# A change to a kernel

A Trainium2 kernel in raw Bass. Each change is traced through the code before it is run; then its result is given, and at the end why.

## The inputs

From the reference program:

~~~python
kernel_name = 'mk_audio_tower_d2_tok_audfeat512_r4_5506f5'
~~~

The reference program's inputs, by name, type and shape:

~~~text
x: float32 [64, 375, 128]
L0_tok_g1: float32 [128]
L0_tok_b1: float32 [128]
L0_tok_Wq: float32 [4, 128, 128]
L0_tok_bq: float32 [4, 128]
L0_tok_Wk: float32 [4, 128, 128]
L0_tok_bk: float32 [4, 128]
L0_tok_Wv: float32 [4, 128, 128]
L0_tok_bv: float32 [4, 128]
L0_tok_Wo: float32 [512, 128]
L0_tok_bo: float32 [128]
L0_tok_g2: float32 [128]
L0_tok_b2: float32 [128]
L0_tok_Wf: float32 [128, 128]
L0_tok_bf: float32 [128]
L0_attn_W: float32 [128, 128]
L0_attn_b: float32 [128]
L0_ffn_Ins_tk: float32 [1, 16, 128]
L0_ffn_gate_w: float32 [128, 8]
L0_ffn_expert_w: float32 [8, 128, 128]
L0_ffn_expert_b: float32 [8, 128]
L0_ffn_gamma_w: float32 [8, 128]
L0_ffn_beta_w: float32 [8, 128, 128]
L0_ffn_rmod_w: float32 [128, 8]
L1_ffn_Wg: float32 [128, 8]
L1_ffn_W1: float32 [8, 128, 256]
L1_ffn_b1: float32 [8, 256]
L1_ffn_W2: float32 [8, 256, 128]
L1_ffn_b2: float32 [8, 128]
~~~

## The kernel

This version passes the check below. Parts that the changes do not touch are left out, as marked.

~~~python
from contextlib import ExitStack
import concourse.bass as bass
from concourse import mybir
F32 = mybir.dt.float32
ALU = mybir.AluOpType
ACT = mybir.ActivationFunctionType
AX = mybir.AxisListType
EPS = 1e-5
LOWEST = -3e38
TAKEN = 3e38
CHOSEN = -2e38
SHIFT = 64.0
def is_live(b, n):
    return not isinstance(b, int) or 0 <= b < n
def wait(eng, sem, value):
    if not isinstance(value, int) or value > 0:
        eng.wait_ge(sem, value)
def wait_apart(eng, sem, value, met):
    if isinstance(value, int):
        eng.wait_ge(sem, value)
    else:
        register = eng.to_reg(value)
        eng.wait_ge(met, 1)
        eng.wait_ge(sem, register)
# ... lines 25 to 37 left out
def audio_tower(nc, x, tab_fwd_cos, tab_fwd_sin, tab_inv_cos, tab_inv_sin,
# ... lines 39 to 41 left out
    N, S, D = x.shape
# ... lines 43 to 45 left out
    C = 2
    P = (T + C - 1) // C
# ... lines 48 to 50 left out
    E = gate_w.shape[1]
# ... lines 52 to 68 left out
    with ExitStack() as ctx:
        def sb(name, shape, dt=F32):
            return ctx.enter_context(nc.sbuf_tensor(name, shape, dt))
        def sem(name):
            return ctx.enter_context(nc.semaphore(name))
        bank = [ctx.enter_context(nc.psum_tensor(f"bank{i}", [128, 512], F32)) for i in range(8)]
        h = sb("h", [P, N, C, D])
        wide = sb("wide", [128, 64 * 256])
        narrow = sb("narrow", [128, 5600])
# ... lines 78 to 85 left out
        wx = sb("wx", [D, E, D])
        gatew = sb("gatew", [D, E])
        wg = sb("wg", [D, E])
        w1 = sb("w1", [D, E, F])
        w2 = sb("w2", [D, E, FC, D])
        cols = sb("cols", [D, 4 + 2 * H])
        b1col = sb("b1col", [D, E, FC])
        b2col = sb("b2col", [D, E])
        g1row = sb("g1row", [P, D])
        bfrow = sb("bfrow", [P, D])
        barow = sb("barow", [P, D])
        crow = sb("crow", [P, D])
        rgrow = sb("rgrow", [P, E])
        bmod = sb("bmod", [C * E, C, D])
# ... lines 100 to 105 stand in the diff
        gates = sb("gates", [P, C, N * E])
        slots = sb("slots", [P, C, N * E])
        taken = {}
        def carve(tensor, start=0):
            taken[0] = start
            def piece(parts, *shape):
                size = 1
                for s in shape:
                    size *= s
                at = taken[0]
                taken[0] = at + size
                assert at + size <= tensor.shape[1], (at + size, tensor.shape)
                ap = tensor[0:parts, at:at + size]
                names = "abcd"[:len(shape)]
                if len(shape) == 1:
                    return ap
                return ap.rearrange(f"p ({' '.join(names)}) -> p {' '.join(names)}",
                                    **{k: s for k, s in zip(names[1:], shape[1:])})
            return piece
        block = ctx.enter_context(nc.Block())
        w_prep = sem("w_prep")
        w_main = sem("w_main")
        w_zero = sem("w_zero")
        w_eb = sem("w_eb")
        c_set = sem("c_set")
        c_set2 = sem("c_set2")
        p_mm = sem("p_mm")
        p_cp = sem("p_cp")
        a_in = [sem(f"a_in{i}") for i in range(2)]
        (a_bn, a_mv, a_ve, a_rstd, a_xn, a_res0, a_res, a_T, a_xT, a_Q, a_Qe, a_K, a_Ke, a_V, a_Ve,
         a_S, a_mx, a_sub, a_exp, a_sum, a_rcp, a_An, a_AT, a_ATe, a_AV, a_y) = [
            sem(s) for s in ("a_bn a_mv a_ve a_rstd a_xn a_res0 a_res a_T a_xT a_Q a_Qe a_K a_Ke a_V a_Ve "
                             "a_S a_mx a_sub a_exp a_sum a_rcp a_An a_AT a_ATe a_AV a_y").split()]
        (b_bn, b_mv, b_ve, b_rstd, b_yn, b_T, b_ynT, b_H, b_h, b_bn2, b_mv2, b_ve2, b_rstd2, b_x, b_res,
# ... lines 140 to 145 stand in the diff
            sem(s) for s in ("c_G c_I c_h c_bn c_mv c_ve c_rstd c_x c_T c_xT c_L c_lg c_m8 c_sel c_mr c_sub "
                             "c_exp c_sum c_rcp c_cu c_c c_CT c_cT c_B c_hb c_E c_stt c_act c_add1 c_add2 "
                             "c_out").split()]
        (d_bn, d_mv, d_ve, d_rstd, d_x, d_T, d_xT, d_G, d_E, d_O, d_rcp, d_h, d_bn2, d_mv2, d_ve2, d_rstd2,
         d_x2, d_T2, d_xT2, d_L, d_mx, d_sub, d_exp, d_sum, d_rcp2, d_S) = [
            sem(s) for s in ("d_bn d_mv d_ve d_rstd d_x d_T d_xT d_G d_E d_O d_rcp d_h d_bn2 d_mv2 d_ve2 "
                             "d_rstd2 d_x2 d_T2 d_xT2 d_L d_mx d_sub d_exp d_sum d_rcp2 d_S").split()]
        (t_mm, t_cp, t_top, t_mr, t_mask, t_scan, t_id0, t_id, t_mm2, t_slot, t_set) = [
            sem(s) for s in "t_mm t_cp t_top t_mr t_mask t_scan t_id0 t_id t_mm2 t_slot t_set".split()]
        (e_bn, e_mv, e_ve, e_rstd, e_x, e_P, e_PG, e_X, e_xe, e_PT, e_PTe, e_H, e_hm, e_V, e_v, e_VT, e_vt,
         e_O, e_o) = [
            sem(s) for s in ("e_bn e_mv e_ve e_rstd e_x e_P e_PG e_X e_xe e_PT e_PTe e_H e_hm e_V e_v e_VT "
                             "e_vt e_O e_o").split()]
        e_out = [sem(f"e_out{i}") for i in range(2)]
        piece = carve(wide, 11376)
# ... lines 161 to 179 left out
        piece = carve(wide)
# ... lines 181 to 190 left out
        piece = carve(narrow)
        A_st = [piece(128, 3, 6) for _ in range(2)]
        A_mv = [piece(128, 3, 2) for _ in range(2)]
        A_ve = [piece(128, 3) for _ in range(2)]
        A_rstd = [piece(128, 3) for _ in range(2)]
        A_mx = [piece(P, C, H) for _ in range(2)]
        A_sm = [piece(P, C, H) for _ in range(2)]
# ... lines 198 to 205 stand in the diff
        B_rstd2 = [piece(P, C) for _ in range(2)]
        B_pw = [piece(NF, 1) for _ in range(2)]
        B_yn = [piece(P, C, D) for _ in range(2)]
        B_ynT = [piece(D, TP) for _ in range(2)]
        B_h = [piece(P, C, D) for _ in range(2)]
# ... lines 211 to 215 left out
        piece = carve(narrow)
# ... lines 217 to 222 left out
        piece = carve(narrow)
        C_st = [piece(P, C, 6) for _ in range(2)]
        C_mv = [piece(P, C, 2) for _ in range(2)]
        C_ve = [piece(P, C) for _ in range(2)]
        C_rstd = [piece(P, C) for _ in range(2)]
        C_lg = [piece(P, C, E + 6) for _ in range(2)]
        C_m8 = [piece(P, C, 8) for _ in range(2)]
        C_sel = [piece(P, C, 8) for _ in range(2)]
        C_mr = [piece(P, C, E + 6) for _ in range(2)]
        C_ex = [piece(P, C, E) for _ in range(2)]
        C_sm = [piece(P, C) for _ in range(2)]
        C_rc = [piece(P, C) for _ in range(2)]
# ... lines 235 to 237 left out
        C_h = [piece(P, C, D) for _ in range(4)]
        C_x = [piece(P, C, D) for _ in range(2)]
        C_xT = [piece(D, TP) for _ in range(4)]
        C_t = piece(P, C, E // 2, D)
        C_u = piece(P, C, 2, D)
# ... lines 243 to 254 stand in the diff
        D_rc2 = [piece(P, C) for _ in range(2)]
        D_lg = [piece(P, C, E) for _ in range(2)]
        D_x = [piece(P, C, D + 1) for _ in range(4)]
        D_xT = [piece(D, TP) for _ in range(2)]
        D_E = [piece(P, C, TP) for _ in range(2)]
        D_x2 = [piece(P, C, D) for _ in range(2)]
# ... lines 261 to 263 left out
        piece = carve(narrow)
# ... lines 265 to 270 left out
        piece = carve(wide)
# ... lines 272 to 274 left out
        piece = carve(narrow)
        E_st = [piece(P, C, 6) for _ in range(2)]
        E_mv = [piece(P, C, 2) for _ in range(2)]
        E_ve = [piece(P, C) for _ in range(2)]
        E_rstd = [piece(P, C) for _ in range(2)]
# ... lines 280 to 287 left out
        def _(sp):
# ... lines 289 to 293 left out
            for dst, src in prep:
                sp.dma_start(dst, src, allow_slow_non_contiguous=True).then_inc(w_prep, 16)
# ... lines 296 to 308 left out
            for dst, src in main:
                sp.dma_start(dst, src, allow_slow_non_contiguous=True).then_inc(w_main, 16)
# ... lines 311 to 313 left out
            def load(t, r):
# ... lines 315 to 317 left out
                wait(sp, a_xn, t - 1)
                if isinstance(t, int) and t < 2:
                    sp.wait_ge(c_set, 1)
# ... lines 321 to 338 left out
        def _(pool):
# ... lines 340 to 345 stand in the diff
            nc.gpsimd.memset(inssel, 0.0)
            nc.gpsimd.memset(ninv, 1.0 / NI)
            for s in range(2):
                nc.gpsimd.memset(A_mv[s], 1.0)
            nc.gpsimd.iota(slotno[:, :], [[1, K]], base=0, channel_multiplier=0,
                           allow_small_or_imprecise_dtypes=True)
            nc.gpsimd.memset(ident[:, :], 0.0).then_inc(c_set, 1)
            pool.wait_ge(c_set, 2)
            nc.gpsimd.affine_select(out=ident[:, :], in_=ident[:, :], compare_op=ALU.not_equal, fill=1.0, base=0,
# ... lines 355 to 370 stand in the diff
                        pool.wait_ge(p_cp, 5)
                    nc.gpsimd.tensor_tensor(h[:, t], A_xn[s][0:P, 1:3, :],
                                            g1row[:, :].unsqueeze(1).broadcast_to([P, C, D]),
                                            ALU.mult).then_inc(a_res0, 1)
                    wait_apart(pool, a_res0, t + 1, c_set)
                    nc.gpsimd.tensor_tensor(h[:, t], h[:, t], crow[:, :].unsqueeze(1).broadcast_to([P, C, D]),
                                            ALU.add).then_inc(a_res, 1)
                b = t - 3
                if is_live(b, N):
                    s = (r - 3) % 2
                    pool.wait_ge(a_rcp, b + 1)
                    for c in range(C):
                        nc.gpsimd.tensor_tensor(A_A[s][c], A_A[s][c],
                                                A_rc[s][:, c, :].unsqueeze(2).broadcast_to([P, H, KV]),
                                                ALU.mult).then_inc(a_An, 1)
            walk(pool, N, LEAD, U, TAIL, phase_a)
# ... lines 387 to 397 stand in the diff
                    wait_apart(pool, b_x, b + 1, c_set)
                    nc.gpsimd.tensor_tensor(h[:, b], B_h[s], B_x[s], ALU.add).then_inc(b_res, 1)
                b = t - 5
                if is_live(b, N):
                    s = (r - 5) % 2
                    wait_apart(pool, b_pw, b + 1, c_set)
# ... lines 404 to 406 left out
            def phase_c(t, r):
# ... lines 408 to 414 stand in the diff
                    wait(pool, c_out, b)
                    half = E // 4
                    nc.gpsimd.tensor_tensor(C_u, C_t[:, :, 0:half, :], C_t[:, :, half:, :], ALU.add)\
                        .then_inc(c_add1, 1)
                    pool.wait_ge(c_add1, b + 1)
                    nc.gpsimd.tensor_tensor(C_u[:, :, 0, :], C_u[:, :, 0, :], C_u[:, :, 1, :], ALU.add)\
                        .then_inc(c_add2, 1)
            walk(pool, N, LEAD, U, TAIL, phase_c)
# ... lines 423 to 438 stand in the diff
                        gate = gates[:, c, E * t:E * t + E] if isinstance(t, int) else gates[:, c, bass.ds(t * E, E)]
                        nc.gpsimd.tensor_tensor(E_PG[0][:, c], E_P[s][:, c],
                                                gate.unsqueeze(2).broadcast_to([P, E, K]),
                                                ALU.mult).then_inc(e_PG, 1)
            walk(pool, N, LEADE, UE, 0, phase_e)
        @block.tensor
        def _(pe):
            mm, tr = nc.tensor.matmul, nc.tensor.transpose
            pe.wait_ge(c_set, 4)
# ... lines 448 to 468 left out
            def phase_a(t, r):
# ... lines 470 to 499 left out
                if is_live(b, N):
                    s = (r - 1) % 2
                    pe.wait_ge(a_xn, b + 1)
# ... lines 503 to 650 left out
            def phase_d(t, r):
# ... lines 652 to 684 left out
                if is_live(b, N):
                    s = (r - 1) % 2
                    pe.wait_ge(d_x, b + 1)
# ... lines 688 to 690 left out
                    last.then_inc(d_T, 1)
                b = t - 4
                if is_live(b, N):
                    s = (r - 4) % 2
                    pe.wait_ge(d_x2, b + 1)
# ... lines 696 to 698 left out
                    last.then_inc(d_T2, 1)
# ... lines 700 to 718 left out
            def phase_e(t, r):
# ... lines 720 to 754 left out
                if is_live(b, N):
                    s = (r - 1) % 2
                    pe.wait_ge(e_x, b + 1)
# ... lines 758 to 788 left out
            walk(pe, N, LEADE, UE, TAILE, phase_e)
# ... lines 790 to 795 stand in the diff
                b = t - 3
                if is_live(b, N):
                    s = (r - 3) % 2
                    for c in range(C):
                        act.wait_ge(a_sub, 2 * b + c + 1)
                        fn(A_A[s][c], A_A[s][c], ACT.Exp, scale=SCALE).then_inc(a_exp, 1)
                b = t - 1
                if is_live(b, N):
# ... lines 804 to 806 left out
                    fn(A_xT[s], bank[0][:, 0:KV + TP], ACT.Identity, bias=cols[:, 1:2], scale=cols[:, 0:1])\
# ... lines 808 to 821 left out
            walk(act, N, LEAD, U, TAIL, phase_a)
# ... lines 823 to 828 stand in the diff
                    act.wait_ge(b_T, b + 1)
                    wait(act, b_H, b - 1)
                    fn(B_ynT[s], bank[0][:, 0:TP], ACT.Identity, bias=cols[:, 3:4], scale=cols[:, 2:3])\
# ... lines 832 to 839 left out
                if is_live(b, N):
# ... lines 841 to 845 left out
                    fn(B_junk, bank[4][0:NF, 0:2 * D], ACT.Square, accum_out=B_pw[s]).then_inc(b_pw, 1)
            walk(act, N, LEAD, U, TAIL, phase_b)
            def phase_c(t, r):
                if isinstance(t, int) and t == 0:
                    act.wait_ge(k_cp, 7)
                if is_live(t, N):
                    s = r % 2
                    wait(act, c_I, t - 1)
                    factor = wfreq[:, t:t + 1] if isinstance(t, int) else wfreq[:, bass.ds(t, 1)]
                    fn(C_G[s], spectra[:, t], ACT.Copy, scale=factor).then_inc(c_G, 1)
# ... lines 856 to 862 left out
                if is_live(b, N):
                    s = (r - 4) % 2
                    wait(act, c_add1, b)
                    for c in range(C):
                        act.wait_ge(c_E, 4 * b + 2 * c + 2)
                        for e in range(E // 2):
                            last = fn(C_t[:, c, e, :], bank[4 + 2 * c][0:P, e * D:(e + 1) * D], ACT.Copy,
                                      scale=C_c[s][:, c, E // 2 + e:E // 2 + e + 1])
# ... lines 871 to 877 left out
                if is_live(b, N):
                    s = (r - 3) % 2
                    act.wait_ge(c_sub, b + 1)
                    fn(C_ex[s], C_ex[s], ACT.Exp).then_inc(c_exp, 1)
            walk(act, N, LEAD, U, TAIL, phase_c)
# ... lines 883 to 888 stand in the diff
                    act.wait_ge(d_G, b + 1)
# ... lines 890 to 895 stand in the diff
                    act.wait_ge(d_T, b + 1)
# ... lines 897 to 899 left out
                if is_live(b, N):
                    s = (r - 4) % 2
# ... lines 902 to 912 stand in the diff
                    act.wait_ge(t_slot, NG)
                u = t - 5
                e0 = 2 * ((r - 5) % 4)
                def gelu(k):
                    act.wait_ge(e_H, u * 2 + k + 1)
                    wait(act, e_V, u * 2 + k - 1)
                    for f in range(FC):
                        fn(E_hm[k][:, f, :], bank[3 + k][:, f * Q4 * K:(f + 1) * Q4 * K], ACT.Gelu,
                           bias=b1col[:, e0 + k, f:f + 1], scale=1.0).then_inc(e_hm, 1)
# ... lines 922 to 941 left out
        def _(dve):
            v = nc.vector
            dve.wait_ge(w_prep, 16 * 10)
            dve.wait_ge(c_set, 3)
# ... lines 946 to 957 left out
            dve.wait_ge(c_set, 4)
            v.tensor_tensor(crow[:, :], bank[3][0:P, 0:D], b1row, ALU.add).then_inc(p_cp, 1)
# ... lines 960 to 965 left out
            v.tensor_tensor(wx[:, :, :], wx[:, :, :], gamrow.unsqueeze(2).broadcast_to([D, E, D]), ALU.mult)\
                .then_inc(p_cp, 1)
            dve.wait_ge(w_eb, 32)
# ... lines 969 to 979 stand in the diff
                    last = v.bn_aggr(mv[0:m, c, :], st[0:m, c, :])
                last.then_inc(s_mv, 1)
            def normalise(b, src, dst, mv, rstd, s_rstd, s_x):
                dve.wait_ge(s_rstd, b + 1)
                for c in range(len(src)):
                    m = src[c].shape[0]
                    last = v.tensor_scalar(dst[c], src[c], mv[0:m, c, 0:1], rstd[0:m, c:c + 1],
                                           ALU.subtract, ALU.mult)
                last.then_inc(s_x, 1)
            def chunks(ap):
                return [ap[:, c, :] for c in range(C)]
            def phase_a(t, r):
                if isinstance(t, int) and t == 0:
                    dve.wait_ge(w_main, 16 * 23)
                if is_live(t, N):
# ... lines 995 to 1001 stand in the diff
                    for i in range(2):
                        dve.wait_ge(a_Q, 2 * b + i + 1)
                        wait(dve, a_S, 2 * (b - 1))
                        v.tensor_tensor(A_QT[s][:, 2 * i:2 * i + 2, :],
# ... lines 1006 to 1011 stand in the diff
                    score = [bank[5 + c][0:P, :].rearrange("p (h k) -> p h k", h=H) for c in range(C)]
                    for c in range(C):
                        dve.wait_ge(a_S, 2 * b + c + 1)
                        v.tensor_reduce(A_mx[s][:, c, :], score[c], AX.X, ALU.max).then_inc(a_mx, 1)
                    for c in range(C):
                        dve.wait_ge(a_mx, 2 * b + c + 1)
                        wait(dve, a_AT, 2 * b + c - 3)
                        v.tensor_tensor(A_A[s][c], score[c], A_mx[s][:, c, :].unsqueeze(2).broadcast_to([P, H, KV]),
                                        ALU.subtract).then_inc(a_sub, 1)
                if is_live(t, N):
# ... lines 1022 to 1024 left out
                    normalise(t, src, [A_xn[s][:, 0, :], A_xn[s][0:P, 1, :], A_xn[s][0:P, 2, :]],
                              A_mv[s], A_rstd[s], a_rstd, a_xn)
                b = t - 3
                if is_live(b, N):
                    for c in range(C):
                        dve.wait_ge(a_exp, 2 * b + c + 1)
                        v.tensor_reduce(A_sm[s_(r, 3)][:, c, :], A_A[s_(r, 3)][c], AX.X, ALU.add).then_inc(a_sum, 1)
                    dve.wait_ge(a_sum, 2 * b + 2)
                    wait(dve, a_An, 2 * (b - 1))
                    v.reciprocal(A_rc[s_(r, 3)], A_sm[s_(r, 3)]).then_inc(a_rcp, 1)
                b = t - 5
                if is_live(b, N):
                    dve.wait_ge(a_AV, b + 1)
                    dve.wait_ge(a_res, b + 1)
                    v.tensor_tensor(h[:, b], bank[2][0:P, 0:C * D].rearrange("p (c d) -> p c d", c=C), h[:, b],
                                    ALU.add).then_inc(a_y, 1)
                b = t - 2
                if is_live(b, N):
# ... lines 1043 to 1045 left out
                    v.tensor_tensor(A_KT[s], bank[3][:, :].rearrange("p (h k) -> p h k", h=H),
                                    cols[:, 4 + H:4 + 2 * H].unsqueeze(2).broadcast_to([D, H, KV]),
                                    ALU.add).then_inc(a_Ke, 1)
            def s_(r, k):
                return (r - k) % 2
            walk(dve, N, LEAD, U, TAIL, phase_a)
# ... lines 1052 to 1062 stand in the diff
                    wait(dve, b_T2, b - 1)
# ... lines 1064 to 1071 stand in the diff
                    dve.wait_ge(b_H, b + 1)
# ... lines 1073 to 1080 stand in the diff
                    dve.wait_ge(b_Q, b + 1)
# ... lines 1082 to 1087 stand in the diff
            dve.wait_ge(b_P, N)
            v.memset(K_sel, LOWEST)
# ... lines 1090 to 1098 left out
            v.match_replace(K_mr, K_sel, K_cr, TAKEN).then_inc(k_own, 1)
            dve.wait_ge(k_own, 1)
            v.tensor_scalar(K_w[:, 1:NF], K_mr[:, 0:ND], TAKEN, 2.0 / DELAYS, ALU.is_equal, ALU.mult).then_inc(k_cp, 1)
# ... lines 1102 to 1105 left out
            for s in range(2):
                v.memset(C_lg[s], LOWEST)
                v.memset(C_sel[s], LOWEST).then_inc(c_set2, 1)
            dve.wait_ge(c_set2, 2)
            dve.wait_ge(b_res, N)
            def phase_c(t, r):
                b = t - 2
                if is_live(b, N):
                    s = (r - 2) % 2
                    wait(dve, c_T, b - 1)
                    normalise(b, chunks(C_h[(r - 2) % 4]), chunks(C_x[s]), C_mv[s], C_rstd[s], c_rstd, c_x)
                b = t - 4
# ... lines 1118 to 1174 stand in the diff
                            if e == 0:
                                dve.wait_ge(c_E, 4 * b + 2 * c + 1)
                            else:
                                dve.wait_ge(c_stt, E * b + 2 * e + c - 1)
                            v.scalar_tensor_tensor(out=acc[:, c, :], in0=bank[3 + 2 * c][0:P, e * D:(e + 1) * D],
                                                   scalar=C_c[s][:, c, e:e + 1], in1=acc[:, c, :],
                                                   op0=ALU.mult, op1=ALU.add).then_inc(c_stt, 1)
            walk(dve, N, LEAD, U, TAIL, phase_c)
            dve.wait_ge(c_out, N)
            for s in range(4):
                last = v.memset(D_x[s][:, :, D:D + 1], 1.0)
# ... lines 1186 to 1239 stand in the diff
            v.memset(T_one, 1.0)
            for s in range(2):
# ... lines 1242 to 1253 left out
            for g in range(NG):
# ... lines 1255 to 1259 left out
                for k in range(rounds):
                    at = g * rounds + k
                    src = T_s[s] if k == 0 else T_w[s]
                    v.max(T_m8[s][0:n], src[0:n, 0:T]).then_inc(t_top, 1)
# ... lines 1264 to 1272 left out
                v.tensor_tensor_scan(T_pos[s][0:n], T_one[0:n], T_w[s][0:n, 0:T], 0.0, ALU.mult, ALU.add)\
                    .then_inc(t_scan, 1)
                dve.wait_ge(t_scan, g + 1)
                v.tensor_tensor(T_pos[s][0:n], T_pos[s][0:n], T_w[s][0:n, 0:T], ALU.mult).then_inc(t_id0, 1)
                dve.wait_ge(t_id0, g + 1)
                wait(dve, t_mm2, g - 1)
                v.tensor_scalar(T_id[s][0:n, 0:T], T_pos[s][0:n], -1.0, None, ALU.add).then_inc(t_id, 1)
# ... lines 1280 to 1282 left out
            def phase_e(t, r):
                if is_live(t, N):
# ... lines 1285 to 1291 stand in the diff
                    wait(dve, e_O, b)
# ... lines 1293 to 1298 stand in the diff
                        no = slots[:, c, E * t:E * t + E] if isinstance(t, int) else slots[:, c, bass.ds(t * E, E)]
                        v.tensor_tensor(E_P[s][:, c], slotno[:, :].unsqueeze(1).broadcast_to([P, E, K]),
                                        no.unsqueeze(2).broadcast_to([P, E, K]), ALU.is_equal).then_inc(e_P, 1)
                    normalise(t, chunks(h[:, t]), chunks(E_x[s]), E_mv[s], E_rstd[s], e_rstd, e_x)
# ... lines 1303 to 1305 left out
                def down(k):
# ... lines 1307 to 1309 left out
                    v.tensor_scalar(E_vt[qs][:, :, e0 + k, :], bank[5][:, 0:Q4 * K].rearrange("p (b k) -> p b k", b=Q4),
                                    b2col[:, e0 + k:e0 + k + 1], None, ALU.add).then_inc(e_v, 1)
# ... lines 1312 to 1314 left out
                if is_live(b, N):
                    dve.wait_ge(e_O, b + 1)
                    v.tensor_tensor(h[:, b], bank[7][0:P, 0:C * D].rearrange("p (c d) -> p c d", c=C), h[:, b],
                                    ALU.add).then_inc(e_o, 1)
# ... lines 1319 to 1348 left out
        args.append(nc.dram_tensor(name, a.shape, _mybir.dt.from_np(a.dtype), kind="ExternalInput").ap())
# ... lines 1350 to 1360 left out
~~~

## The check

Each version is built for the chip and then run in the instruction-level simulator with its race detector on. The run must end, and the outputs must be finite and agree with the reference within bounds. A version can fail by a data race, a semaphore race, a deadlock, NaN or inf, wrong values, a read of memory that it has not written, or a refusal by the build. The simulator fills memory that was never written with NaN and refuses most reads of bytes that still belong to an earlier tile. The race detector takes semaphore waits and drains, with what follows from them, as order. Queue order serves between TensorE's matmuls and transposes, except in the row-tile case below; on another engine it does not order a compute instruction's write after an earlier compute instruction's read, whatever the distance. It also counts as data races, when nothing orders them, two engines on one PSUM bank and 32-partition quadrant, reads included; two matmuls from different row tiles of one tiling mode into one bank and quadrant; and two Pool instructions in which different Q7 cores both read or both write the same 16 partitions, the cores being counted from each operand's start partition. A wait on an engine's compute instruction covers its earlier compute instructions. Most reads of SBUF or PSUM bytes last written under another tensor's name are refused, padding included.

## Change 1, to the kernel above

~~~diff
--- before.py
+++ after.py
@@ -100,6 +100,7 @@
         slotno = sb("slotno", [P, K])
         mhalf = sb("mhalf", [128, 4])
         epsilon = sb("epsilon", [128, 4])
+        nought = sb("nought", [128, 4])
         mshift = sb("mshift", [128, 1])
         power = sb("power", [NF, N])
         wfreq = sb("wfreq", [NF, N])
@@ -140,6 +141,7 @@
          b_T2, b_xT, b_Q, b_q, b_F, b_pw, b_P) = [
             sem(s) for s in ("b_bn b_mv b_ve b_rstd b_yn b_T b_ynT b_H b_h b_bn2 b_mv2 b_ve2 b_rstd2 b_x b_res "
                              "b_T2 b_xT b_Q b_q b_F b_pw b_P").split()]
+        b_sc, d_sc, d_sc2 = sem("b_sc"), sem("d_sc"), sem("d_sc2")
         k_mm, k_cp, k_own = sem("k_mm"), sem("k_cp"), sem("k_own")
         (c_G, c_I, c_h, c_bn, c_mv, c_ve, c_rstd, c_x, c_T, c_xT, c_L, c_lg, c_m8, c_sel, c_mr, c_sub, c_exp,
          c_sum, c_rcp, c_cu, c_c, c_CT, c_cT, c_B, c_hb, c_E, c_stt, c_act, c_add1, c_add2, c_out) = [
@@ -198,8 +200,8 @@
         A_rc = [piece(P, C, H) for _ in range(2)]
         B_st = [piece(P, C, 6) for _ in range(2)]
         B_mv = [piece(P, C, 2) for _ in range(2)]
-        B_ve = [piece(P, C) for _ in range(2)]
-        B_rstd = [piece(P, C) for _ in range(2)]
+        B_ve = [piece(P, 2, C) for _ in range(2)]
+        B_sc = [piece(P, 2, C) for _ in range(2)]
         B_st2 = [piece(P, C, 6) for _ in range(2)]
         B_mv2 = [piece(P, C, 2) for _ in range(2)]
         B_ve2 = [piece(P, C) for _ in range(2)]
@@ -243,12 +245,12 @@
         piece = carve(narrow)
         D_st = [piece(P, C, 6) for _ in range(2)]
         D_mv = [piece(P, C, 2) for _ in range(2)]
-        D_ve = [piece(P, C) for _ in range(2)]
-        D_rstd = [piece(P, C) for _ in range(2)]
+        D_ve = [piece(P, 2, C) for _ in range(2)]
+        D_sc = [piece(P, 2, C) for _ in range(2)]
         D_st2 = [piece(P, C, 6) for _ in range(2)]
         D_mv2 = [piece(P, C, 2) for _ in range(2)]
-        D_ve2 = [piece(P, C) for _ in range(2)]
-        D_rstd2 = [piece(P, C) for _ in range(2)]
+        D_ve2 = [piece(P, 2, C) for _ in range(2)]
+        D_sc2 = [piece(P, 2, C) for _ in range(2)]
         D_rc = [piece(P, C) for _ in range(2)]
         D_mx = [piece(P, C) for _ in range(2)]
         D_sm = [piece(P, C) for _ in range(2)]
@@ -340,6 +342,7 @@
             for s in range(2):
                 nc.gpsimd.memset(A_xq[s], 0.0)
             nc.gpsimd.memset(epsilon[:, :], EPS)
+            nc.gpsimd.memset(nought[:, :], 0.0)
             nc.gpsimd.memset(mhalf[:, :], -0.5).then_inc(c_set, 1)
             nc.gpsimd.memset(ebz, 0.0).then_inc(w_zero, 1)
             nc.gpsimd.memset(mshift[:, :], -SHIFT)
@@ -355,16 +358,25 @@
                                     pattern=[[-1, 128]], channel_multiplier=1).then_inc(c_set, 1)
             pool.wait_ge(w_prep, 16 * 10)
             nc.gpsimd.tensor_tensor(b1row, b1row, borow, ALU.add).then_inc(c_set, 1)
-            def root(b, r, var, ve, rstd, e_sem, r_sem, n_mv, freed):
+            def root(b, var, ve, rstd, e_sem, r_sem, n_mv, freed):
                 pool.wait_ge(n_mv, b + 1)
                 wait(pool, freed, b - 1)
                 nc.gpsimd.tensor_tensor(ve, var, epsilon[0:ve.shape[0], 0:ve.shape[1]], ALU.add).then_inc(e_sem, 1)
                 pool.wait_ge(e_sem, b + 1)
                 nc.gpsimd.tensor_tensor(rstd, ve, mhalf[0:ve.shape[0], 0:ve.shape[1]], ALU.pow).then_inc(r_sem, 1)
+            def root_and_bias(b, mv, ve, scale, e_sem, r_sem, s_sem, n_mv, freed):
+                pool.wait_ge(n_mv, b + 1)
+                wait(pool, freed, b - 1)
+                nc.gpsimd.tensor_tensor(ve[:, 1, :], nought[0:P, 0:C], mv[:, :, 0], ALU.subtract)
+                nc.gpsimd.tensor_tensor(ve[:, 0, :], mv[:, :, 1], epsilon[0:P, 0:C], ALU.add).then_inc(e_sem, 1)
+                pool.wait_ge(e_sem, b + 1)
+                nc.gpsimd.tensor_tensor(scale[:, 0, :], ve[:, 0, :], mhalf[0:P, 0:C], ALU.pow).then_inc(r_sem, 1)
+                pool.wait_ge(r_sem, b + 1)
+                nc.gpsimd.tensor_tensor(scale[:, 1, :], ve[:, 1, :], scale[:, 0, :], ALU.mult).then_inc(s_sem, 1)
             def phase_a(t, r):
                 if is_live(t, N):
                     s = r % 2
-                    root(t, r, A_mv[s][:, :, 1], A_ve[s], A_rstd[s], a_ve, a_rstd, a_mv, a_xn)
+                    root(t, A_mv[s][:, :, 1], A_ve[s], A_rstd[s], a_ve, a_rstd, a_mv, a_xn)
                     wait_apart(pool, a_xn, t + 1, c_set)
                     if isinstance(t, int) and t == 0:
                         pool.wait_ge(w_main, 16 * 23)
@@ -387,11 +399,11 @@
             def phase_b(t, r):
                 if is_live(t, N):
                     s = r % 2
-                    root(t, r, B_mv[s][:, :, 1], B_ve[s], B_rstd[s], b_ve, b_rstd, b_mv, b_yn)
+                    root_and_bias(t, B_mv[s], B_ve[s], B_sc[s], b_ve, b_rstd, b_sc, b_mv, b_yn)
                 b = t - 2
                 if is_live(b, N):
                     s = (r - 2) % 2
-                    root(b, r, B_mv2[s][:, :, 1], B_ve2[s], B_rstd2[s], b_ve2, b_rstd2, b_mv2, b_x)
+                    root(b, B_mv2[s][:, :, 1], B_ve2[s], B_rstd2[s], b_ve2, b_rstd2, b_mv2, b_x)
                 b = t - 3
                 if is_live(b, N):
                     s = (r - 3) % 2
@@ -408,7 +420,7 @@
                 b = t - 1
                 if is_live(b, N):
                     s = (r - 1) % 2
-                    root(b, r, C_mv[s][:, :, 1], C_ve[s], C_rstd[s], c_ve, c_rstd, c_mv, c_x)
+                    root(b, C_mv[s][:, :, 1], C_ve[s], C_rstd[s], c_ve, c_rstd, c_mv, c_x)
                 b = t - 4
                 if is_live(b, N):
                     pool.wait_ge(c_act, C * (b + 1))
@@ -423,16 +435,16 @@
             def phase_d(t, r):
                 if is_live(t, N):
                     s = r % 2
-                    root(t, r, D_mv[s][:, :, 1], D_ve[s], D_rstd[s], d_ve, d_rstd, d_mv, d_x)
-                b = t - 3
-                if is_live(b, N):
-                    s = (r - 3) % 2
-                    root(b, r, D_mv2[s][:, :, 1], D_ve2[s], D_rstd2[s], d_ve2, d_rstd2, d_mv2, d_x2)
+                    root_and_bias(t, D_mv[s], D_ve[s], D_sc[s], d_ve, d_rstd, d_sc, d_mv, d_x)
+                b = t - 3
+                if is_live(b, N):
+                    s = (r - 3) % 2
+                    root_and_bias(b, D_mv2[s], D_ve2[s], D_sc2[s], d_ve2, d_rstd2, d_sc2, d_mv2, d_x2)
             walk(pool, N, LEAD, U, TAIL, phase_d)
             def phase_e(t, r):
                 if is_live(t, N):
                     s = r % 2
-                    root(t, r, E_mv[s][:, :, 1], E_ve[s], E_rstd[s], e_ve, e_rstd, e_mv, e_x)
+                    root(t, E_mv[s][:, :, 1], E_ve[s], E_rstd[s], e_ve, e_rstd, e_mv, e_x)
                     wait_apart(pool, e_P, C * (t + 1), c_set)
                     wait(pool, e_PT, C * t)
                     for c in range(C):
@@ -790,6 +802,11 @@
         @block.scalar
         def _(act):
             fn, copy = nc.scalar.activation, nc.scalar.copy
+            def normalise(b, src, dst, scale, s_scale, s_x):
+                act.wait_ge(s_scale, b + 1)
+                for c in range(C):
+                    last = fn(dst[c], src[:, c, :], ACT.Identity, bias=scale[:, 1, c:c + 1], scale=scale[:, 0, c:c + 1])
+                last.then_inc(s_x, 1)
             def phase_a(t, r):
                 if isinstance(t, int) and t == 0:
                     act.wait_ge(w_main, 16 * 23)
@@ -823,6 +840,11 @@
             def phase_b(t, r):
                 if isinstance(t, int) and t == 0:
                     act.wait_ge(a_y, N)
+                b = t - 1
+                if is_live(b, N):
+                    s = (r - 1) % 2
+                    wait(act, b_T, b - 1)
+                    normalise(b, h[:, b], [B_yn[s][:, c, :] for c in range(C)], B_sc[s], b_sc, b_yn)
                 b = t - 1
                 if is_live(b, N):
                     s = (r - 1) % 2
@@ -883,6 +905,18 @@
             def phase_d(t, r):
                 if isinstance(t, int) and t == 0:
                     act.wait_ge(c_out, N)
+                    act.wait_ge(c_set2, 3)
+                b = t - 6
+                if is_live(b, N):
+                    s = (r - 6) % 2
+                    act.wait_ge(d_sub, b + 1)
+                    fn(D_lg[s], D_lg[s], ACT.Exp).then_inc(d_exp, 1)
+                b = t - 1
+                if is_live(b, N):
+                    s = (r - 1) % 2
+                    wait(act, d_T, b - 3)
+                    wait(act, d_O, b - 3)
+                    normalise(b, h[:, b], [D_x[(r - 1) % 4][:, c, 0:D] for c in range(C)], D_sc[s], d_sc, d_x)
                 b = t - 2
                 if is_live(b, N):
                     s = (r - 2) % 2
@@ -890,6 +924,11 @@
                     wait(act, d_O, b - 1)
                     fn(D_E[s].rearrange("p c k -> p (c k)"), bank[1][0:P, 0:C * TP], ACT.Exp,
                        bias=mshift[0:P, :]).then_inc(d_E, 1)
+                b = t - 4
+                if is_live(b, N):
+                    s = (r - 4) % 2
+                    wait(act, d_T2, b - 1)
+                    normalise(b, h[:, b], [D_x2[s][:, c, :] for c in range(C)], D_sc2[s], d_sc2, d_x2)
                 b = t - 1
                 if is_live(b, N):
                     s = (r - 1) % 2
@@ -902,11 +941,6 @@
                     act.wait_ge(d_T2, b + 1)
                     wait(act, d_L, b - 1)
                     copy(D_xT2[s], bank[3][:, 0:TP]).then_inc(d_xT2, 1)
-                b = t - 5
-                if is_live(b, N):
-                    s = (r - 5) % 2
-                    act.wait_ge(d_sub, b + 1)
-                    fn(D_lg[s], D_lg[s], ACT.Exp).then_inc(d_exp, 1)
             walk(act, N, LEAD, U, TAIL, phase_d)
             def phase_e(t, r):
                 if isinstance(t, int) and t == 0:
@@ -969,11 +1003,11 @@
             v.scalar_tensor_tensor(out=bmod[:, :, :].rearrange("p c d -> p (c d)"),
                                    in0=ebz.rearrange("p c d -> p (c d)"), scalar=gamcol,
                                    in1=bank[7][0:CE, 0:C * D], op0=ALU.mult, op1=ALU.add).then_inc(p_cp, 1)
-            def stats(b, src, st, mv, s_bn, s_mv):
+            def measure(src, st, s_bn):
                 for c in range(len(src)):
-                    m = src[c].shape[0]
-                    last = v.bn_stats(st[0:m, c, :], src[c])
+                    last = v.bn_stats(st[0:src[c].shape[0], c, :], src[c])
                 last.then_inc(s_bn, 1)
+            def condense(b, src, st, mv, s_bn, s_mv):
                 wait_apart(dve, s_bn, b + 1, c_set)
                 for c in range(len(src)):
                     m = src[c].shape[0]
@@ -995,7 +1029,7 @@
                     s = r % 2
                     src = [A_xk[s]] + chunks(A_xq[s])
                     wait_apart(dve, a_in[s], dma_count(t, s, 2, 16 * (C + 1)), c_set)
-                    stats(t, src, A_st[s], A_mv[s], a_bn, a_mv)
+                    measure(src, A_st[s], a_bn)
                 b = t - 2
                 if is_live(b, N):
                     s = (r - 2) % 2
@@ -1006,6 +1040,8 @@
                                         bank[1 + i][:, 0:2 * TP].rearrange("p (h k) -> p h k", h=2),
                                         cols[:, 4 + 2 * i:6 + 2 * i].unsqueeze(2).broadcast_to([D, 2, TP]),
                                         ALU.add).then_inc(a_Qe, 1)
+                if is_live(t, N):
+                    condense(t, src, A_st[r % 2], A_mv[r % 2], a_bn, a_mv)
                 b = t - 3
                 if is_live(b, N):
                     s = (r - 3) % 2
@@ -1052,11 +1088,6 @@
             def phase_b(t, r):
                 if isinstance(t, int) and t == 0:
                     dve.wait_ge(a_y, N)
-                b = t - 1
-                if is_live(b, N):
-                    s = (r - 1) % 2
-                    wait(dve, b_T, b - 1)
-                    normalise(b, chunks(h[:, b]), chunks(B_yn[s]), B_mv[s], B_rstd[s], b_rstd, b_yn)
                 b = t - 3
                 if is_live(b, N):
                     s = (r - 3) % 2
@@ -1064,8 +1095,7 @@
                     wait(dve, b_res, b - 1)
                     normalise(b, chunks(B_h[s]), chunks(B_x[s]), B_mv2[s], B_rstd2[s], b_rstd2, b_x)
                 if is_live(t, N):
-                    s = r % 2
-                    stats(t, chunks(h[:, t]), B_st[s], B_mv[s], b_bn, b_mv)
+                    measure(chunks(h[:, t]), B_st[r % 2], b_bn)
                 b = t - 2
                 if is_live(b, N):
                     s = (r - 2) % 2
@@ -1073,8 +1103,12 @@
                     wait(dve, b_res, b - 1)
                     v.tensor_tensor(B_h[s], bank[1][0:P, 0:C * D].rearrange("p (c d) -> p c d", c=C),
                                     bfrow[:, :].unsqueeze(1).broadcast_to([P, C, D]), ALU.add).then_inc(b_h, 1)
+                if is_live(t, N):
+                    condense(t, chunks(h[:, t]), B_st[r % 2], B_mv[r % 2], b_bn, b_mv)
+                b = t - 2
+                if is_live(b, N):
                     wait_apart(dve, b_h, b + 1, c_set)
-                    stats(b, chunks(B_h[s]), B_st2[s], B_mv2[s], b_bn2, b_mv2)
+                    measure(chunks(B_h[s]), B_st2[s], b_bn2)
                 b = t - 4
                 if is_live(b, N):
                     s = (r - 4) % 2
@@ -1082,6 +1116,10 @@
                     wait(dve, b_F, b - 1)
                     v.tensor_tensor(B_q[s], bank[3][0:P, 0:C * D].rearrange("p (c d) -> p c d", c=C),
                                     barow[:, :].unsqueeze(1).broadcast_to([P, C, D]), ALU.add).then_inc(b_q, 1)
+                b = t - 2
+                if is_live(b, N):
+                    s = (r - 2) % 2
+                    condense(b, chunks(B_h[s]), B_st2[s], B_mv2[s], b_bn2, b_mv2)
             walk(dve, N, LEAD, U, TAIL, phase_b)
             ND = NF - 1
             dve.wait_ge(k_mm, 1)
@@ -1118,57 +1156,80 @@
                 if is_live(b, N):
                     s = (r - 4) % 2
                     dve.wait_ge(c_exp, b + 1)
+                    v.tensor_reduce(C_sm[s], C_ex[s], AX.X, ALU.add).then_inc(c_sum, 1)
+                b = t - 5
+                if is_live(b, N):
+                    dve.wait_ge(c_add2, b + 1)
+                    dve.wait_ge(c_stt, E * (b + 1))
+                    v.tensor_tensor(h[:, b], C_h[(r - 5) % 4], C_u[:, :, 0, :], ALU.add).then_inc(c_out, 1)
+                b = t - 4
+                if is_live(b, N):
+                    s = (r - 4) % 2
+                    dve.wait_ge(c_sum, b + 1)
+                    v.reciprocal(C_rc[s], C_sm[s]).then_inc(c_rcp, 1)
                     dve.wait_ge(c_mr, b + 1)
-                    v.tensor_reduce(C_sm[s], C_ex[s], AX.X, ALU.add).then_inc(c_sum, 1)
-                    dve.wait_ge(c_sum, b + 1)
                     v.scalar_tensor_tensor(out=C_ex[s], in0=C_mr[s][:, :, 0:E], scalar=TAKEN, in1=C_ex[s],
                                            op0=ALU.is_equal, op1=ALU.mult).then_inc(c_cu, 1)
-                    v.reciprocal(C_rc[s], C_sm[s]).then_inc(c_rcp, 1)
+                b = t - 1
+                if is_live(b, N):
+                    dve.wait_ge(c_I, b + 1)
+                    wait(dve, c_out, b - 3)
+                    v.tensor_tensor(C_h[(r - 1) % 4], bank[0][0:P, 0:C * D].rearrange("p (c d) -> p c d", c=C),
+                                    h[:, b], ALU.add).then_inc(c_h, 1)
+                b = t - 4
+                if is_live(b, N):
+                    s = (r - 4) % 2
                     dve.wait_ge(c_rcp, b + 1)
                     dve.wait_ge(c_cu, b + 1)
                     wait(dve, c_CT, b - 1)
                     wait(dve, c_act, C * (b - 1))
                     v.tensor_tensor(C_c[s], C_ex[s], C_rc[s].unsqueeze(2).broadcast_to([P, C, E]), ALU.mult)\
                         .then_inc(c_c, 1)
-                b = t - 5
-                if is_live(b, N):
-                    dve.wait_ge(c_add2, b + 1)
-                    dve.wait_ge(c_stt, E * (b + 1))
-                    v.tensor_tensor(h[:, b], C_h[(r - 5) % 4], C_u[:, :, 0, :], ALU.add).then_inc(c_out, 1)
-                b = t - 1
-                if is_live(b, N):
-                    s = (r - 1) % 2
-                    dve.wait_ge(c_I, b + 1)
-                    wait(dve, c_out, b - 3)
-                    v.tensor_tensor(C_h[(r - 1) % 4], bank[0][0:P, 0:C * D].rearrange("p (c d) -> p c d", c=C),
-                                    h[:, b], ALU.add).then_inc(c_h, 1)
-                    wait_apart(dve, c_h, b + 1, c_set)
-                    stats(b, chunks(C_h[(r - 1) % 4]), C_st[s], C_mv[s], c_bn, c_mv)
                 b = t - 3
                 if is_live(b, N):
                     s = (r - 3) % 2
                     dve.wait_ge(c_L, b + 1)
                     v.tensor_tensor(C_lg[s][:, :, 0:E], bank[2][0:P, 0:C * E].rearrange("p (c e) -> p c e", c=C),
                                     rgrow[:, :].unsqueeze(1).broadcast_to([P, C, E]), ALU.add).then_inc(c_lg, 1)
+                b = t - 1
+                if is_live(b, N):
+                    wait_apart(dve, c_h, b + 1, c_set)
+                    measure(chunks(C_h[(r - 1) % 4]), C_st[(r - 1) % 2], c_bn)
+                b = t - 3
+                if is_live(b, N):
+                    s = (r - 3) % 2
                     wait_apart(dve, c_lg, b + 1, c_set)
                     for c in range(C):
                         last = v.max(C_m8[s][:, c, :], C_lg[s][:, c, 0:E])
                     last.then_inc(c_m8, 1)
+                b = t - 1
+                if is_live(b, N):
+                    s = (r - 1) % 2
+                    condense(b, chunks(C_h[(r - 1) % 4]), C_st[s], C_mv[s], c_bn, c_mv)
+                b = t - 3
+                if is_live(b, N):
+                    s = (r - 3) % 2
                     dve.wait_ge(c_m8, b + 1)
                     v.tensor_tensor(C_ex[s], C_lg[s][:, :, 0:E], C_m8[s][:, :, 0:1].broadcast_to([P, C, E]),
                                     ALU.subtract).then_inc(c_sub, 1)
                     v.tensor_copy(C_sel[s][:, :, 0:2], C_m8[s][:, :, 0:2]).then_inc(c_sel, 1)
-                    wait_apart(dve, c_sel, b + 1, c_set)
-                    for c in range(C):
-                        last = v.match_replace(C_mr[s][:, c, :], C_sel[s][:, c, :], C_lg[s][:, c, :], TAKEN)
-                    last.then_inc(c_mr, 1)
-                b = t - 4
-                if is_live(b, N):
-                    s = (r - 4) % 2
+                b = t - 4
+                if is_live(b, N):
                     acc = C_h[(r - 4) % 4]
                     dve.wait_ge(c_B, b + 1)
                     v.tensor_tensor(acc, bank[7][0:P, 128:128 + C * D].rearrange("p (c d) -> p c d", c=C), acc,
                                     ALU.add).then_inc(c_hb, 1)
+                b = t - 3
+                if is_live(b, N):
+                    s = (r - 3) % 2
+                    wait_apart(dve, c_sel, b + 1, c_set)
+                    for c in range(C):
+                        last = v.match_replace(C_mr[s][:, c, :], C_sel[s][:, c, :], C_lg[s][:, c, :], TAKEN)
+                    last.then_inc(c_mr, 1)
+                b = t - 4
+                if is_live(b, N):
+                    s = (r - 4) % 2
+                    acc = C_h[(r - 4) % 4]
                     dve.wait_ge(c_hb, b + 1)
                     for e in range(E // 2):
                         for c in range(C):
@@ -1186,54 +1247,60 @@
             last.then_inc(c_set2, 1)
             dve.wait_ge(c_set2, 3)
             def phase_d(t, r):
-                b = t - 1
-                if is_live(b, N):
-                    s = (r - 1) % 2
-                    wait(dve, d_T, b - 3)
-                    wait(dve, d_O, b - 3)
-                    normalise(b, chunks(h[:, b]), [D_x[(r - 1) % 4][:, c, 0:D] for c in range(C)], D_mv[s], D_rstd[s],
-                              d_rstd, d_x)
-                b = t - 4
-                if is_live(b, N):
-                    s = (r - 4) % 2
-                    wait(dve, d_T2, b - 1)
-                    normalise(b, chunks(h[:, b]), chunks(D_x2[s]), D_mv2[s], D_rstd2[s], d_rstd2, d_x2)
                 b = t - 6
                 if is_live(b, N):
                     s = (r - 6) % 2
                     dve.wait_ge(d_exp, b + 1)
                     v.tensor_reduce(D_sm[s], D_lg[s], AX.X, ALU.add).then_inc(d_sum, 1)
+                if is_live(t, N):
+                    measure(chunks(h[:, t]), D_st[r % 2], d_bn)
+                b = t - 6
+                if is_live(b, N):
+                    s = (r - 6) % 2
                     dve.wait_ge(d_sum, b + 1)
                     v.reciprocal(D_rc2[s], D_sm[s]).then_inc(d_rcp2, 1)
+                b = t - 3
+                o = bank[2][0:P, 0:C * (D + 1)].rearrange("p (c d) -> p c d", c=C)
+                if is_live(b, N):
+                    s = (r - 3) % 2
+                    dve.wait_ge(d_O, b + 1)
+                    v.reciprocal(D_rc[s], o[:, :, D]).then_inc(d_rcp, 1)
+                if is_live(t, N):
+                    condense(t, chunks(h[:, t]), D_st[r % 2], D_mv[r % 2], d_bn, d_mv)
+                if is_live(b, N):
+                    dve.wait_ge(d_rcp, b + 1)
+                    for c in range(C):
+                        last = v.scalar_tensor_tensor(out=h[:, b, c, :], in0=o[:, c, 0:D], scalar=D_rc[s][:, c:c + 1],
+                                                      in1=h[:, b, c, :], op0=ALU.mult, op1=ALU.add)
+                    last.then_inc(d_h, 1)
+                b = t - 5
+                lg = bank[4][0:P, 0:C * E].rearrange("p (c e) -> p c e", c=C)
+                if is_live(b, N):
+                    s = (r - 5) % 2
+                    dve.wait_ge(d_L, b + 1)
+                    v.tensor_reduce(D_mx[s], lg, AX.X, ALU.max).then_inc(d_mx, 1)
+                b = t - 6
+                if is_live(b, N):
+                    s = (r - 6) % 2
                     dve.wait_ge(d_rcp2, b + 1)
                     dst = gates[:, :, E * b:E * b + E] if isinstance(b, int) else gates[:, :, bass.ds(b * E, E)]
                     v.tensor_tensor(dst, D_lg[s], D_rc2[s].unsqueeze(2).broadcast_to([P, C, E]), ALU.mult)\
                         .then_inc(d_S, 1)
-                if is_live(t, N):
-                    s = r % 2
-                    stats(t, chunks(h[:, t]), D_st[s], D_mv[s], d_bn, d_mv)
-                b = t - 3
-                if is_live(b, N):
-                    s = (r - 3) % 2
-                    o = bank[2][0:P, 0:C * (D + 1)].rearrange("p (c d) -> p c d", c=C)
-                    dve.wait_ge(d_O, b + 1)
-                    v.reciprocal(D_rc[s], o[:, :, D]).then_inc(d_rcp, 1)
-                    dve.wait_ge(d_rcp, b + 1)
-                    for c in range(C):
-                        last = v.scalar_tensor_tensor(out=h[:, b, c, :], in0=o[:, c, 0:D], scalar=D_rc[s][:, c:c + 1],
-                                                      in1=h[:, b, c, :], op0=ALU.mult, op1=ALU.add)
-                    last.then_inc(d_h, 1)
+                b = t - 3
+                if is_live(b, N):
+                    s = (r - 3) % 2
                     wait_apart(dve, d_h, b + 1, c_set)
-                    stats(b, chunks(h[:, b]), D_st2[s], D_mv2[s], d_bn2, d_mv2)
+                    measure(chunks(h[:, b]), D_st2[s], d_bn2)
                 b = t - 5
                 if is_live(b, N):
                     s = (r - 5) % 2
-                    lg = bank[4][0:P, 0:C * E].rearrange("p (c e) -> p c e", c=C)
-                    dve.wait_ge(d_L, b + 1)
-                    v.tensor_reduce(D_mx[s], lg, AX.X, ALU.max).then_inc(d_mx, 1)
                     dve.wait_ge(d_mx, b + 1)
                     v.tensor_tensor(D_lg[s], lg, D_mx[s].unsqueeze(2).broadcast_to([P, C, E]),
                                     ALU.subtract).then_inc(d_sub, 1)
+                b = t - 3
+                if is_live(b, N):
+                    s = (r - 3) % 2
+                    condense(b, chunks(h[:, b]), D_st2[s], D_mv2[s], d_bn2, d_mv2)
             walk(dve, N, LEAD, U, TAIL, phase_d)
             dve.wait_ge(d_S, N)
             dve.wait_ge(d_T2, N)
@@ -1285,7 +1352,7 @@
                     s = r % 2
                     if isinstance(t, int) and t == 0:
                         dve.wait_ge(t_slot, NG)
-                    stats(t, chunks(h[:, t]), E_st[s], E_mv[s], e_bn, e_mv)
+                    measure(chunks(h[:, t]), E_st[s], e_bn)
                 b = t - 9
                 if is_live(b, N):
                     dve.wait_ge(e_VT, b + 1)
@@ -1293,6 +1360,7 @@
                     v.tensor_copy(E_v.rearrange("p n d -> p (n d)"), bank[6][0:KB, 0:NB * D]).then_inc(e_vt, 1)
                 if is_live(t, N):
                     s = r % 2
+                    condense(t, chunks(h[:, t]), E_st[s], E_mv[s], e_bn, e_mv)
                     for c in range(C):
                         wait(dve, e_X, t - 1)
                         wait(dve, e_PG, C * (t - 1))
~~~

### Trace

1. Inventory, in the diff's order.
   - A new SBUF tensor `nought` [128,4] and three semaphores `b_sc`, `d_sc`, `d_sc2`.
   - `B_ve`, `B_sc`, `D_ve`, `D_sc`, `D_ve2`, `D_sc2` become [P,2,C] in `narrow`.
   - Pool: a memset of `nought`, a new `root_and_bias`, and `root` loses `r`. Phases B and D use `root_and_bias` for `B_mv`, `D_mv`, `D_mv2`.
   - ScalarE: a new `normalise`; phase B writes `B_yn`; phase D writes `D_x` and `D_x2`; Exp on `D_lg` moves from t-5 to t-6; new wait `c_set2` 3.
   - DVE: `stats` is split into `measure` and `condense`; phases A, B, C, D, E are reordered; three `normalise` calls leave DVE (`B_yn`, `D_x`, `D_x2`), with their waits on `b_rstd`, `d_rstd`, `d_rstd2`.

2. `nought`: is it written before its first read? Pool memsets it ahead of the mhalf memset (c_set 1) and the ident memset (c_set 2), then runs `pool.wait_ge(c_set, 2)`. That wait covers the memset. All operands are SBUF fp32 starting at partition 0, so each Q7 core stays in its own 16 partitions.

3. Inside `root_and_bias`, at b: the subtract writes `ve[:,1,:]`, the add writes `ve[:,0,:]` and increments e_sem. The wait for b+1 covers both, pow is followed by a wait on r_sem, and mult increments s_sem. Slot reuse: `wait(pool, freed, b - 1)` requires ScalarE's normalise of b-2, which itself waited s_sem b-1. Both `ve` and `scale` of b-2 are therefore finished with.

4. Space: `narrow` grows by 8 elements in A/B and 16 in D. The remaining pieces are left out, so the total cannot be formed; the growth is small. Semaphores come to about 153 of the 256 on the core, of which some are reserved.

5. ScalarE operands: Identity with `[P,1]` bias and scale APs, SBUF in and out, is legal. (x·rstd) + (-mean·rstd) equals the former value apart from rounding.

6. Phase A: `condense(t)` now follows the wait for a_Q(t-2). Can that close a cycle? Pool's iteration t stops in `root` for a_mv, then at once for a_xn(t), and a_xn(t) already came after the Q block in the old order. Nothing else consumes a_mv, so no new cycle. `src` is not reassigned in between. `A_mv[s]`: normalise(t-1) on DVE still waited a_rstd t, which covers Pool's reads of t-2. `A_st[s]`: condense(t-1) waits a_bn t, and that measure was issued after condense(t-2).

7. Phase B, `B_mv`: DVE lost its wait on `b_rstd`. What now orders bn_aggr(t) into `B_mv[t%2]` after Pool's read for t-2? At t=2, `dve.wait_ge(b_H, b + 1)` with b=0 stands before `condense(2)`. b_H(0) comes of the chain b_ynT, b_T, b_yn, b_sc (the PE links are partly left out), hence of Pool's root_and_bias(0). For t≥3, normalise(t-3) also waits b_rstd2 t-2, which on Pool follows root_and_bias(t-1). Held. ScalarE's reads of h[:, b] follow `act.wait_ge(a_y, N)`; Pool's later write of h[:, b] follows b_x, far behind b_yn.

8. Phase C on DVE, iteration t.
   - The reduce of t-4 comes first, then c_out(t-5). Its c_add2(t-5) needs c_act(t-5), which ScalarE issues before c_exp(t-4), already awaited. No cycle there.
   - `C_h[(t-1)%4]` is the slot out(t-5) reads; `wait(dve, c_out, b - 3)` is t-4, exactly that output.
   - The in-place write of `C_ex` follows the c_sum wait.
   - `C_mv` is covered by normalise(t-2) waiting c_rstd t-1.
   - match_replace(t-3) now follows c_hb; only DVE reads `C_mr`, in the next iteration behind c_mr.
   - c_c(t-4) now stands behind c_I(t-1); PE's order there is left out.

9. Phase D, ScalarE. It waits c_out N and c_set2 3, so h is complete, the ones column is written, and DVE's phase C is over before `D_x` lands on the same `narrow` bytes. The write of `D_x` touches 0:D, the memset D:D+1. DVE's write of h[:, b] waits d_O(b), which comes after the normalise that read h[:, b]. Reading h for `D_x2` follows d_sc2, after condense2, after d_h. D_lg: Exp at t-6 follows d_sub from DVE iteration t-1, and DVE's reduce in iteration t awaits it.

10. Phase D, `D_mv2`: condense2(b) writes the slot Pool read for b-2. At t=5 (b=2), `dve.wait_ge(d_L, b + 1)` with b=0 precedes it, and d_L(0) comes after d_x2(0) and d_sc2(0). Closed.

11. Phase D, `D_mv`: the same question. Slots: `D_mv[r % 2]`, so trip 2 rewrites slot 0. Pool's trip 0 reads `mv[:, :, 0]` and `mv[:, :, 1]` of slot 0 after `pool.wait_ge(n_mv, 1)`. The old DVE code ran normalise(t-1) first, waiting d_rstd t; at t=2 that was 2, so both Pool trips were done. That block has gone to ScalarE. DVE's waits in the new phase_d, all printed:
   - t=0: measure(0), the d_bn 1 wait, condense(0).
   - t=1: measure(1), the d_bn 2 wait, condense(1).
   - t=2: the t-6, t-3 and t-5 blocks are all dead (b = -4, -1, -3); only measure(2), the d_bn 3 wait, and bn_aggr into `D_mv[0]`.

   d_bn is incremented by DVE itself. Nothing DVE has awaited depends on Pool's phase D.

12. Could an earlier wait or another route give the order? `dve.wait_ge(c_set2, 3)` is DVE's own, and `c_out, N` belongs to phase C. Pool's wait on d_x orders only Pool. The Trainium skill's overview says engines run in parallel and synchronise only through semaphores, so DVE may reach trip 2 while Pool is still at trip 0. The suspicion stands for t=2.

13. Is t≥3 the same? At t=3, d_O(0) is awaited before condense(3). It needs d_E(0), which ScalarE issues in its iteration 2 after normalise(1), itself behind d_sc 2. That covers Pool's trip 1, and middle trips follow the same pattern. Only trip 2 is bare, and it occurs whenever N>2, which the lead, loop and tail structure suggests.

14. Phase E: condense follows the e_vt copy; normalise stays on DVE and awaits e_rstd, so `E_mv` keeps its order.

15. Weighing: the uncovered write is `bn_aggr` into `D_mv[0]` at trip 2 against Pool's subtract and add of trip 0. The detector works from waits, so it should flag this whatever the timing; values would probably still be right. The unseen PE order of step 8 leaves a small chance of a hang. The forecast is a data race in phase D.

Verdict before the run: it fails with a data race (chance of passing: 6 in 100).

### Result

The version failed with a data race.

~~~text
RaceCondition: Single-core race (core 0)
WRITE(narrow) without proper synchronization with prior op READ(narrow) which is Pool instruction #1174, but this WRITE is only synchronized with Pool instructions through #1172.
Prior Instruction I-1095 :  PL TensorTensor out=[dt.float32@narrow_set+32:[[5600, 124], [1, 2]]] in=[dt.float32@narrow_set+25:[[5600, 124], [2, 2]], dt.float32@epsilon_set:[[4, 124], [1, 2]]] op=AluOpType.add  update:S[d_ve]++1
Current Instruction I-8337 : DVE BNStatsAggregate wait:S[d_bn]>=3 out=[dt.float32@narrow_set+24:[[5600, 124], [1, 2]]] in=[dt.float32@narrow_set:[[5600, 124], [1, 6]]] 
~~~

## Trying a fix

Step 11 found this: DVE's `BNStatsAggregate` behind `S[d_bn]>=3` writes `narrow_set+24`, `D_mv[0]`, unordered after Pool #1174's read at +25. Trip t needs Pool's `d_ve` at t-1; waiting on it before `measure` also covers the subtract and all later trips.

~~~diff
--- before.py
+++ after.py
@@ -1254,4 +1254,5 @@
                     v.tensor_reduce(D_sm[s], D_lg[s], AX.X, ALU.add).then_inc(d_sum, 1)
                 if is_live(t, N):
+                    wait(dve, d_ve, t - 1)
                     measure(chunks(h[:, t]), D_st[r % 2], d_bn)
                 b = t - 6
~~~

At t=2 the wait asks for `d_ve` 1, which Pool's add of trip 0 raises after its subtract, so both reads of `D_mv[0]` precede `condense(2)`. The count needs only `d_mv` of t-2 and older work, and the removed wait on `d_rstd` asked for more, so a new deadlock is unlikely. `B_mv` and `D_mv2` stay ordered by `b_H` and `d_L`. The main risk is a second fault in reordered code or left-out lines. Chance of passing: 87 in 100.

The patched version passed the check.

The run confirms that the added wait closes the race and that no second fault stood behind it; the patched version was not run on a chip. The patch cures the fault and keeps the whole change. Placed before `measure`, it also holds `bn_stats`, which writes only `D_st` and needs nothing from Pool. That `B_mv` and `D_mv2` stay ordered through `b_H` and `d_L` rests partly on left-out PE lines.

## Why change 1 failed

The rule comes from the check: semaphore waits make order, and DVE and Pool share no queue. Before the change, DVE's own `normalise(t-1)` stood ahead of the statistics of trip t and waited for `d_rstd` to reach t, which put Pool's reads of trip t-2 in the past.

The Trainium skill's overview calls unsynchronised concurrent access to the same memory a real hazard. Nothing orders the two on a chip, but whether Pool would lag long enough to read the new statistics is not run.

The trace in hindsight. Steps 11 and 12 decided it, and the slot, the trip and the engines hold. Steps 7, 8, 10 and 13 rest partly on left-out PE lines, such as `d_O(0)` needing `d_E(0)`. The patched version adds no wait for `B_mv` or `D_mv2` and passes, so the order that steps 7 and 10 found for them is there. Step 8 is wrong in one detail on which nothing turns: in DVE's `phase_c` the reduce of t-4 does not come first, since `normalise` of t-2 stands ahead of it. Its doubt of a hang on `c_I` did not come true: the patched version keeps that DVE order in phase C and runs to its end. Whether trips from 3 on needed the new wait was not run, since the patch applies it to them too.

To carry over. When a consumer moves to another engine, list the waits that leave with it and check, for every trip that reuses a slot and for the first such trip above all, that the producer's write is still ordered after every other engine's reads of that slot, by a wait of its own or through a chain of waits.
